# A change to a kernel

A Trainium2 kernel in raw Bass. Each change is traced through the code before it is run; then its result is given, and at the end why.

## The inputs

From the reference program:

~~~python
kernel_name = 'mk_decoder_postln_d4_seqx_r4_d8b339'
~~~

The reference program's inputs, by name, type and shape:

~~~text
x: float32 [2, 1024, 256]
ctx_1024: float32 [2, 77, 256]
mask_BxSxS2_ik1: int32 [2, 1024, 77]
mask_BxSxS2_if1: int32 [2, 1024, 77]
L0_attn_Wq: float32 [256, 256]
L0_attn_bq: float32 [256]
L0_attn_Wdown: float32 [256, 64]
L0_attn_bdown: float32 [64]
L0_attn_Wup: float32 [64, 512]
L0_attn_bup: float32 [512]
L0_attn_Wout: float32 [256, 256]
L0_attn_bout: float32 [256]
L0_xattn_Wq: float32 [256, 256]
L0_xattn_bq: float32 [256]
L0_xattn_Wk: float32 [256, 256]
L0_xattn_bk: float32 [256]
L0_xattn_Wv: float32 [256, 256]
L0_xattn_bv: float32 [256]
L0_xattn_Wo: float32 [256, 256]
L0_xattn_bo: float32 [256]
L0_ffn_w_gate: float32 [1024, 256]
L0_ffn_w_up: float32 [1024, 256]
L0_ffn_w_down: float32 [256, 1024]
L1_attn_wq: float32 [256, 256]
L1_attn_w_down: float32 [256, 128]
L1_attn_wk_up: float32 [128, 256]
L1_attn_wv_up: float32 [128, 256]
L1_attn_wo: float32 [256, 256]
L1_xattn_hW: float32 [256, 256]
L1_xattn_hb: float32 [256]
L1_xattn_cW: float32 [256, 256]
L1_xattn_cb: float32 [256]
L1_xattn_qW: float32 [256, 256]
L1_xattn_qb: float32 [256]
L1_xattn_kW: float32 [256, 256]
L1_xattn_kb: float32 [256]
L1_xattn_vW: float32 [256, 256]
L1_xattn_vb: float32 [256]
L1_xattn_oW: float32 [256, 256]
L1_xattn_ob: float32 [256]
L1_ffn_wr: float32 [256, 8]
L1_ffn_br: float32 [8]
L1_ffn_w1: float32 [8, 256, 1024]
L1_ffn_b1: float32 [8, 1024]
L1_ffn_w2: float32 [8, 1024, 256]
L1_ffn_b2: float32 [8, 256]
L2_attn_Wq: float32 [1024, 256]
L2_attn_Wk: float32 [1024, 256]
L2_attn_Wv: float32 [1024, 256]
L2_attn_Wo: float32 [256, 1024]
L2_attn_Wg: float32 [1024, 256]
L2_attn_Wog: float32 [1024, 256]
L2_attn_Wd: float32 [16, 256]
L2_attn_bd: float32 [16]
L2_attn_norm_w: float32 [1024]
L2_xattn_Wq: float32 [256, 256]
L2_xattn_bq: float32 [256]
L2_ffn_Wr: float32 [256, 8]
L2_ffn_W1: float32 [8, 256, 1024]
L2_ffn_W2: float32 [8, 1024, 256]
L3_attn_Wq: float32 [1024, 256]
L3_attn_Wk: float32 [1024, 256]
L3_attn_Wv: float32 [1024, 256]
L3_attn_Wo: float32 [256, 1024]
L3_attn_bo: float32 [256]
L3_xattn_Wq: float32 [256, 256]
L3_xattn_bq: float32 [256]
L3_xattn_Wk: float32 [256, 256]
L3_xattn_bk: float32 [256]
L3_xattn_Wv: float32 [256, 256]
L3_xattn_bv: float32 [256]
L3_xattn_Wo: float32 [256, 256]
L3_xattn_bo: float32 [256]
L3_ffn_w1: float32 [1024, 256]
L3_ffn_b1: float32 [1024]
L3_ffn_w2: float32 [256, 1024]
L3_ffn_b2: float32 [256]
~~~

## The kernel

This version passes the check below. Parts that the changes do not touch are left out, as marked.

~~~python
import math
from contextlib import ExitStack
import numpy as np
import concourse.bass as bass
from concourse import mybir
F32 = mybir.dt.float32
BF16 = mybir.dt.bfloat16
F16 = mybir.dt.float16
FP8 = mybir.dt.float8e4
I32 = mybir.dt.int32
ALU = mybir.AluOpType
ACT = mybir.ActivationFunctionType
X_AXIS = mybir.AxisListType.X
P = 128
B, T, D = 2, 1024, 256
N = B * T
KT = D // P
CW = 512
NCH = N // CW
S2 = 77
H = 16
DH = D // H
G = 4
NG = H // G
TT = T // P
# ... lines 26 to 28 left out
class Mem:
    def __init__(self, nc, name):
        self.nc, self.name, self.ctx, self.sems = nc, name, ExitStack(), []
# ... lines 32 to 38 left out
    def sb(self, name, shape, dt=F32):
        return self.ctx.enter_context(self.nc.sbuf_tensor(f"{self.name}_{name}", shape, dt))
    def ps(self, name, shape, dt=F32):
        return self.ctx.enter_context(self.nc.psum_tensor(f"{self.name}_{name}", shape, dt))
    def sem(self, name):
        self.sems.append(self.nc.alloc_semaphore(f"{self.name}_{name}"))
        return self.sems[-1]
def over(ap, n):
    return ap.unsqueeze(1).broadcast_to([ap.shape[0], n, ap.shape[1]])
def along(ap, n):
    return ap.unsqueeze(2).broadcast_to([ap.shape[0], ap.shape[1], n])
class Core:
    def __init__(self, nc, A):
        self.nc, self.A = nc, A
        sb = nc.alloc_sbuf_tensor
        self.xT = sb("xT", [P, KT, N], F32)
        self.yT = sb("yT", [P, KT, N], F32)
        self.x_tok = sb("x_tok", [P, N // P, D], F32)
        self.ident = sb("ident", [P, P], F32)
        self.mean_w = sb("mean_w", [P, P], F32)
# ... lines 59 to 76 stand in the diff
        self.tok_loaded = nc.alloc_semaphore("tok_loaded")
        self.ident_loaded = nc.alloc_semaphore("ident_loaded")
        self.loaded = nc.alloc_semaphore("core_loaded")
        self.ones_set = nc.alloc_semaphore("core_set")
def load_stage(nc, core):
    with nc.Block() as block:
        @block.vector
        def _(dve):
            nc.vector.memset(core.mean_w[:], 1.0 / D).then_inc(core.ones_set, 1)
            nc.vector.memset(core.eps[:], 1e-5).then_inc(core.ones_set, 1)
            nc.vector.memset(core.one[:], 1.0).then_inc(core.ones_set, 1)
# ... lines 88 to 97 stand in the diff
    weights = ExitStack()
    room = weights.enter_context(nc.sbuf_tensor("L1_attn_room", [P, 4096], F32))
    return v_all, weights, room, Early(nc, "L1_attn", A, {"wdown": tile(KT, P), "wq": tile(KT, 2 * D), "wv": tile(D), "wk": tile(2, D),
                                                          "cos": tile(T), "sin": tile(T)}, room=room)
def paged_attention_stage(nc, core, following, held, early):
    A = core.A
# ... lines 104 to 116 left out
    SHARE = {P: 4, 2 * P: 2}
    UNITS = [(tt, j, SHARE.get(width(tt, c), 1), c) for tt in range(TT) for c in range(tt * P // CW + 1)
# ... lines 119 to 121 left out
    parts_dram = [nc.dram_tensor(f"{name}_{n}_parts", (NP3, NI, G * DH, T), BF16, kind="Internal").ap() for n in "qk"]
    den_dram = nc.dram_tensor(f"{name}_den_dram", (G, T), F32, kind="Internal").ap()
    inv_dram = nc.dram_tensor(f"{name}_inv_dram", (G, T), F32, kind="Internal").ap()
    v_all, weights, _, early = early
    wq = early.tiles["wq"].rearrange("p k (r d) -> p k r d", r=2)
    wk, wv, wdown, cos, sin = [early.tiles[n] for n in ("wk", "wv", "wdown", "cos", "sin")]
    with held:
        with weights, Mem(nc, name + "_qkv") as m:
# ... lines 130 to 133 left out
            parts = m.sb("parts", [P, 2, NP3, T], BF16)
# ... lines 135 to 137 left out
            part_done = [m.sem(f"part{n}_done") for n in range(NP3)]
# ... lines 139 to 236 left out
        SLOTS = 3
        with Mem(nc, name) as m:
            Q = m.sb("Q", [P, SLOTS, G, T], BF16)
            K = m.sb("K", [P, SLOTS, G, T], BF16)
# ... lines 241 to 278 left out
            def _(sp):
# ... lines 280 to 283 left out
                def load(it):
                    par = it % SLOTS
                    for stack, which in ((Q, 0), (K, 1)):
                        for n, part in enumerate(PARTS[which]):
                            src = parts_dram[which][part:part + 1, it:it + 1, :, :].rearrange("c i (j d) t -> (c i d) j t", d=DH)
                            sp.dma_start(stack[n * DH:(n + 1) * DH, par, :, :], src).then_inc(stack_loaded[par], 16)
# ... lines 290 to 334 left out
            def _(pe):
# ... lines 336 to 343 left out
                for it in range(NI):
                    par = it % SLOTS
                    def values(n):
                        tc, gt = STEPS[n]
                        lo = max(0, gt * P - tc * CW)
# ... lines 349 to 357 left out
                    for n, (tc, gt) in enumerate(STEPS):
                        lo = max(0, gt * P - tc * CW)
# ... lines 360 to 393 left out
            def _(act):
                act.wait_ge(neg_turned, 1)
                nc.scalar.copy(negT[:], Tp[0:NP3 * G * TT, :]).then_inc(neg_copied, 1)
                for it in range(NI):
                    for e in range(NE):
                        tc, gt = STEPS[e // 2]
                        lo = max(0, gt * P - tc * CW)
# ... lines 401 to 490 left out
def head_mixing_stage(nc, core, early, room):
    A = core.A
# ... lines 493 to 497 left out
    with Mem(nc, "L0_attn") as m:
# ... lines 499 to 509 left out
        mixed = [m.sb("mixed0", [P, H, H, DH])[:], room[1][:].rearrange("p (a h d) -> p a h d", h=H, d=DH)]
        sc = [m.sb(f"sc{u}", [P, H, H]) for u in range(2)]
        mx = m.sb("mx", [P, H])
# ... lines 513 to 520 left out
        tail = Tail(m, core, [y_ps[:]], [x_ps[:]], 2, ((0, 1, 2, 3), (4, 5), (6, 7)))
# ... lines 522 to 528 left out
        ROOTS = {9: 0, 13: 1, 17: 2}
        TURNS = {11: (0,), 12: (1,), 13: (2,), 14: (3,), 15: (4,), 16: (5,)}
        AFTER = (6, 7)
        keys = lambda n: kv[n % 3][:, :, 0, :]
# ... lines 533 to 535 left out
        def _(sp):
# ... lines 537 to 545 left out
            for c in range(NCH):
                if c:
# ... lines 548 to 555 stand in the diff
        def _(pe):
            pe.wait_ge(loaded, ALL)
# ... lines 558 to 585 left out
            def turn(n):
# ... lines 587 to 589 left out
                of = o[n % 2][:].rearrange("p h d -> p (h d)")
# ... lines 591 to 712 left out
        def _(pool):
# ... lines 714 to 721 left out
            for n in range(NT_):
                products(n)
                if n % 4 == 1:
# ... lines 725 to 727 left out
                    nc.gpsimd.tensor_tensor(x, x, over(bout[:], 4), ALU.add).then_inc(biased, 1)
# ... lines 729 to 732 left out
def masked_heads_stage(nc, core, early, bit):
    A = core.A
# ... lines 735 to 739 left out
    F = H // J
    with Mem(nc, name) as m:
# ... lines 742 to 749 left out
        mx = m.sb("mx", [P, H])
# ... lines 751 to 758 left out
        tail = Tail(m, core, [x_ps[:, 0:KT, :].rearrange("p k n -> p (k n)").unsqueeze(1)], [x_ps[:, KT:2 * KT, :]], 1,
                    (tuple(range(8)), tuple(range(8, 12)), tuple(range(12, 16))))
        ROOTS = {9: 0, 13: 1, 17: 2}
# ... lines 762 to 767 left out
        block = m.ctx.enter_context(nc.Block())
# ... lines 769 to 775 stand in the diff
            for mt in range(KT):
# ... lines 777 to 794 left out
            def scores(n):
# ... lines 796 to 798 left out
                for mt in range(KT):
                    for j in range(J):
                        rows = slice(32 * j, 32 * j + 32)
# ... lines 802 to 899 left out
        def _(dve):
# ... lines 901 to 913 left out
            def softmax_in(n):
                t = s[n % 4]
                rows = t[:].rearrange("p j f k -> p (j f) k")
# ... lines 917 to 961 left out
def bit_ffn_stage(nc, core, weights, values, following):
    F = 1024
    FT = F // P
    NT_ = N // P
    QT = 4
    with Mem(nc, "L0_ffn") as m:
# ... lines 968 to 982 left out
        g_ps, u_ps, h_ps = m.ps("g_ps", [P, F]), m.ps("u_ps", [P, F]), m.ps("h_ps", [P, FT, P])
        y_ps, x_ps = m.ps("y_ps", [P, 2, D]), m.ps("x_ps", [P, KT, 2 * P])
        xq_ps = [h_ps[:, 4 * u:4 * u + 4, :].bitcast(BF16).rearrange("p a (b n) -> p (a b n)", b=2) for u in range(2)]
        tail = Tail(m, core, [y_ps[:]], [x_ps[:]], 2, ((0, 1, 2, 3), (4, 5), (6, 7)))
        ROOTS = {9: 0, 13: 1, 17: 2}
# ... lines 988 to 1187 left out
def float_ffn_stage(nc, core, early):
    F = 1024
    FT = F // P
# ... lines 1191 to 1193 left out
    UNITS = CW // (2 * P)
    with Mem(nc, "L3_ffn") as m:
# ... lines 1196 to 1201 left out
        tail = Tail(m, core, [y[:] for y in yq], [], 2, ((0, 1), (2, 3), (4, 5), (6,), (7,)))
        w2_ready, b2_ready, h_mm, hq_ready, out_mm, stored = [m.sem(n) for n in (
# ... lines 1204 to 1216 left out
        def _(pe):
# ... lines 1218 to 1226 left out
            def down(u):
                c, half = u // UNITS, u % UNITS
                pe.wait_ge(hq_ready, (c + 1) * FT)
                if u >= 2:
                    pe.wait_ge(tail.y_mm, u - 1)
# ... lines 1232 to 1247 left out
        def _(act):
            act.wait_ge(early.loaded, early.all)
            for c in range(NCH):
                for f in range(FT):
                    n = c * FT + f
                    act.wait_ge(h_mm, n + 1)
                    if c >= 2 and f == 0:
                        act.wait_ge(out_mm, (c - 1) * UNITS)
                    nc.scalar.activation(hq[c % 2][:, f, :], h_ps[n % 4][:], ACT.Relu, bias=b1[:, f:f + 1], saturate=False).then_inc(hq_ready, 1)
        @block.vector
        def _(dve):
# ... lines 1259 to 1262 left out
            for u in range(N // (2 * P)):
# ... lines 1264 to 1266 left out
                nc.vector.tensor_tensor(yq[u % 2][:], y_ps[u % 2][:], over(b2q[:], 2), ALU.add).then_inc(tail.y_mm, 1)
# ... lines 1268 to 1272 left out
            tail.norm(dve, 3)
# ... lines 1274 to 1280 stand in the diff
    most = max(t for _, _, t in order)
    groups = len(order)
    size = [t for _, _, t in order]
    before = [sum(size[:g]) for g in range(groups + 1)]
# ... lines 1285 to 1291 stand in the diff
        w2 = [x[:, KT * F:KT * F + FT * D].rearrange("p (k n) -> p k n", k=FT) for x in w]
        b1 = [x[:, KT * F + FT * D:KT * F + FT * D + FT] for x in w]
        b2 = [x[:, WW - D:WW] for x in w]
        xg = [m.sb(f"xg{u}", [P, most, D]) for u in range(2)]
# ... lines 1296 to 1302 stand in the diff
        tail = Tail(m, core, [], [h[:, r, :].rearrange("p (k n) -> p k n", k=KT) for h in h_ps for r in range(2)], 2,
# ... lines 1304 to 1344 stand in the diff
                        pe.wait_ge(sem["xg_copied"], k - 1)
                    for kt in range(KT):
                        ins = nc.tensor.transpose(t_ps[k % 2][:, kt, :], xg[u][:, t, kt * P:(kt + 1) * P], core.ident[:])
                    ins.then_inc(sem["xg_turned"], 1)
            def up(g):
                u = g % 2
                pe.wait_ge(w_loaded[u], 16 * (g // 2 + 1))
                pe.wait_ge(sem["xg_copied"], before[g + 1])
                for f in range(FT):
                    n = g * FT + f
                    if n >= 2:
                        pe.wait_ge(sem["act_done"], n - 1)
# ... lines 1357 to 1360 left out
                    ins.then_inc(sem["h_mm"], 1)
            def down(g):
                u = g % 2
                pe.wait_ge(sem["act_done"], (g + 1) * FT)
                for t in range(size[g]):
                    k = before[g] + t
                    if k >= 2:
                        pe.wait_ge(sem["y_copied"], k - 1)
                    for f in range(FT):
                        ins = nc.tensor.matmul(y_ps[k % 2][:], h[:, f, t * P:(t + 1) * P], w2[u][:, f, :], start=f == 0, stop=f == FT - 1)
                    ins.then_inc(sem["y_mm"], 1)
            turn(0)
            pe.wait_ge(keys.made, 1)
            pe.wait_ge(keys.kq_ready, 2)
# ... lines 1375 to 1382 left out
        def _(act):
            keys.copies(act, banks)
            for g in range(groups):
                n = size[g] * P
                act.wait_ge(w_loaded[g % 2], 16 * (g // 2 + 1))
                if g:
                    act.wait_ge(sem["y_mm"], before[g])
                for f in range(FT):
# ... lines 1391 to 1397 stand in the diff
            keys.sums(dve, banks)
            def turned(g):
                for t in range(size[g]):
                    k = before[g] + t
                    dve.wait_ge(sem["xg_turned"], k + 1)
                    nc.vector.tensor_copy(xgT[g % 2][:, :, t * P:(t + 1) * P], t_ps[k % 2][:]).then_inc(sem["xg_copied"], 1)
# ... lines 1404 to 1410 stand in the diff
                    nc.vector.tensor_tensor(yg[g % 2][:, t, :], y_ps[k % 2][:], b2[g % 2], ALU.add).then_inc(sem["y_copied"], 1)
            turned(0)
            for g in range(groups):
                if g + 1 < groups:
# ... lines 1415 to 1430 stand in the diff
                tail.statistics(dve, u)
# ... lines 1432 to 1436 left out
        def _(pool):
            def weights(g):
# ... lines 1439 to 1466 stand in the diff
def first_greatest(nc, step, src, first, mx, tmp, out):
    step(nc.vector.tensor_reduce(mx, src, X_AXIS, ALU.max))
    step(nc.vector.tensor_tensor(tmp, src, along(mx, E_), ALU.is_equal))
    step(nc.vector.tensor_tensor(tmp, tmp, over(first, NT), ALU.mult))
    step(nc.vector.tensor_reduce(mx, tmp, X_AXIS, ALU.max))
# ... lines 1472 to 1483 stand in the diff
        tmp, hot = m.sb("tmp", [P, NT, E_]), m.sb("hot", [P, NT, E_])
        mx = m.sb("mx", [P, NT])
# ... lines 1486 to 1488 left out
        ends = m.sb("ends", [P, 2, E_])
        base = m.sb("base", [P, 2])
        twice, after, unit, wrap, single_at, pair_at, shift, limit, start = [m.sb(n, [P, 1]) for n in (
            "twice", "after", "unit", "wrap", "single_at", "pair_at", "shift", "limit", "start")]
# ... lines 1493 to 1506 stand in the diff
            pe.wait_ge(hot_ready, 1)
            nc.tensor.transpose(t_ps[:, 0:P], hot[:].rearrange("p n e -> p (n e)"), core.ident[:]).then_inc(hot_turned, 1)
            pe.wait_ge(counted, 1)
            nc.tensor.matmul(c_ps[:, 0:1], w["same8"], cum[:, P - 1:P], start=True, stop=True)
            nc.tensor.matmul(c_ps[:, 1:2], w["earlier8"], cum[:, P - 1:P], start=True, stop=True).then_inc(totals_mm, 1)
            pe.wait_ge(units_ready, 1)
            for k in range(2):
                nc.tensor.matmul(e_ps[:, k * E_:(k + 1) * E_], counts[0:E_, k:k + 1].broadcast_to([E_, P]), w["upto"][0:E_, :], start=True, stop=True)
# ... lines 1515 to 1520 stand in the diff
            steps = [0]
            def step(ins):
                steps[0] += 1
                ins.then_inc(r_step, 1)
                dve.wait_ge(r_step, steps[0])
            dve.wait_ge(early.loaded, early.all)
            first_greatest(nc, step, core.scores[:], w["first"], mx[:], tmp[:], hot[:]).then_inc(hot_ready, 1)
# ... lines 1528 to 1533 left out
            V.tensor_tensor(counts[:, 1:2], counts[:, 1:2], counts[:, 0:1], ALU.subtract).then_inc(units_ready, 1)
# ... lines 1535 to 1558 left out
            left = owner[:, PAIRS:GROUPS1]
            step(V.tensor_tensor(left, left, alone[:], ALU.subtract))
            step(V.tensor_tensor(left, left, pair_left[:], ALU.mult))
            step(V.tensor_tensor(left, left, alone[:], ALU.add))
# ... lines 1563 to 1570 stand in the diff
    with Mem(nc, "L2_router") as m:
        pr, p2, tmp = m.sb("pr", [P, NT, E_]), m.sb("p2", [P, NT, E_]), m.sb("tmp", [P, NT, E_])
        hot1, hot2 = m.sb("hot1", [P, NT, E_]), m.sb("hot2", [P, NT, E_])
        mx = m.sb("mx", [P, NT])
        g, hit_all = m.sb("g", [P, N]), m.sb("hit_all", [P, N], BF16)
        gT, g2, hit, equal, rank, kept, gate, number = [m.sb(n, [P, P]) for n in ("gT", "g2", "hit", "equal", "rank", "kept", "gate", "number")]
        low, cand, digit = m.sb("low", [P, 1], I32), m.sb("cand", [P, 1], I32), m.sb("digit", [P, 1], I32)
# ... lines 1578 to 1584 stand in the diff
        r_step, g_ready, g2_turned, g_turned, g2_mm, rep_mm, counted, c_mm, tied, ties_mm, kept_counted, start_mm, gate_ready, numbered, stored, exp_in, exp_done = [m.sem(n) for n in (
            "r_step", "g_ready", "g2_turned", "g_turned", "g2_mm", "rep_mm", "counted", "c_mm", "tied", "ties_mm", "kept_counted", "start_mm", "gate_ready",
            "numbered", "stored", "exp_in", "exp_done")]
# ... lines 1588 to 1595 stand in the diff
            pe.wait_ge(g_ready, 1)
            nc.tensor.transpose(t_ps[:, 0:P], p2[:].rearrange("p n e -> p (n e)"), core.ident[:]).then_inc(g2_turned, 1)
            pe.wait_ge(g_turned, 1)
            for n in range(NT):
                rows = slice(n // 4 * 32, n // 4 * 32 + 32)
# ... lines 1601 to 1604 left out
            for d in range(len(SHIFTS)):
                pe.wait_ge(counted, d + 1)
                nc.tensor.matmul(c_ps[:, 0:1], w["same8"], enough[:], start=True, stop=True).then_inc(c_mm, 1)
            pe.wait_ge(tied, 2)
            nc.tensor.matmul(c_ps[:, 1:2], w["same8"], over_cap[:], start=True, stop=False)
            nc.tensor.matmul(c_ps[:, 1:2], w["earlier8"], ties[:], start=False, stop=True).then_inc(ties_mm, 1)
            pe.wait_ge(kept_counted, 1)
            nc.tensor.matmul(c_ps[:, 2:3], w["earlier8"], rank[:, P - 1:P], start=True, stop=True).then_inc(start_mm, 1)
            pe.wait_ge(gate_ready, 1)
# ... lines 1614 to 1619 stand in the diff
            nc.scalar.activation(pr[:], pr[:], ACT.Exp).then_inc(exp_done, 1)
        @block.vector
        def _(dve):
            steps = [0]
            def step(ins):
                steps[0] += 1
                ins.then_inc(r_step, 1)
                dve.wait_ge(r_step, steps[0])
# ... lines 1628 to 1631 left out
            V.tensor_tensor(pr[:], core.scores[:], along(mx[:], E_), ALU.subtract).then_inc(exp_in, 1)
# ... lines 1633 to 1649 left out
            for d, shift in enumerate(SHIFTS):
                step(V.tensor_tensor(cand[:], low[:], w["digits"][:, d:d + 1], ALU.bitwise_or))
                step(V.tensor_scalar(hit_all[:], g[:], cand[:].bitcast(F32), 0.0, ALU.is_ge, ALU.add, accum_out=cnt[:]))
                V.tensor_scalar(enough[:], cnt[:], float(CAP), None, ALU.is_ge).then_inc(counted, 1)
# ... lines 1654 to 1674 left out
            numbers = n_ps[:, 0:P].rearrange("p (n e) -> p n e", e=E_)
            gates = k_ps[:, 0:P].rearrange("p (n e) -> p n e", e=E_)
# ... lines 1677 to 1699 stand in the diff
CH = T // P
def pair_turns(eng, turn, lag):
    NI = B * NP
    def at(n):
# ... lines 1704 to 1716 left out
def past(eng, sem, n):
    if not (isinstance(n, int) and n <= 0):
        eng.wait_ge(sem, n)
# ... lines 1720 to 1723 left out
        (job, lead, _), t = earlier[-1]
        past(eng, read[job], t + lead + 1)
def gated_linear_attention_stage(nc, core):
    A = core.A
# ... lines 1728 to 1730 left out
    with Mem(nc, name) as m:
# ... lines 1732 to 1741 left out
        bc = [[m.sb(f"bc{n}_{j}", [P, CH, P]) for j in range(2)] for n in range(2)]
# ... lines 1743 to 1759 left out
        mm = {n: m.sem(f"{n}_mm") for n, _, _ in JOBS}
        read = {n: m.sem(f"{n}_read") for n, _, _ in JOBS}
        loaded, set_, wo_normed = m.sem("loaded"), m.sem("set"), m.sem("wo_normed")
# ... lines 1763 to 1770 left out
        tail = Tail(m, core, [y.rearrange("p (t d) -> p t d", d=D) for y in halves(X[0]) + halves(X[1])],
                    [t.rearrange("p (k n) -> p k n", k=KT) for t in halves(X[3]) + halves(X[2])], 2, ((0, 1, 2, 3), (4, 5), (6,), (7,)))
# ... lines 1773 to 1775 left out
        def _(sp):
            def weights(par, hp):
                sp.dma_start(w[par][:].rearrange("p k r n -> p (k r n)"),
                             A[f"{name}_w"][bass.ds(hp, 1), :, :].rearrange("o p n -> p (o n)")).then_inc(w_loaded[par], 16)
# ... lines 1780 to 1786 left out
            def load(par, b, hp):
                for j in range(2):
                    row = core.decays[bass.ds(hp * 2 + j, 1), b * T:(b + 1) * T]
                    sp.dma_start(bc[par][j][:].rearrange("p c n -> p (c n)"), row.broadcast_to([P, T])).then_inc(d_loaded[par], 16)
                    sp.dma_start(bp[par][DL * j:DL * j + DL, :], row.broadcast_to([DL, T])).then_inc(d_loaded[par], 16)
# ... lines 1792 to 1809 left out
        def _(pe):
# ... lines 1811 to 1816 left out
            def turn(n, half, par, b, has_next, has_this, has_last):
                for job, lead, xn in pair_jobs(JOBS, n):
# ... lines 1819 to 1851 left out
                    elif job == "s1":
                        buffer_read(pe, JOBS, read, n, JOBS.index(("s0", 0, BUF["s0"])), BUF["s0"])
                        pe.wait_ge(q_copied, n + 1)
                        for c in range(CH):
                            for j in range(2):
                                rows, cols = slice(DL * j, DL * j + DL), slice(c * P, (c + 1) * P)
# ... lines 1858 to 2032 left out
def first_order_attention_stage(nc, core):
    A = core.A
# ... lines 2035 to 2037 left out
    with Mem(nc, name) as m:
# ... lines 2039 to 2066 left out
        mm = {n: m.sem(f"{n}_mm") for n in ("q", "kv", "k", "s", "v", "norm", "v_part", "den", "small", "kt", "spread", "out", "over")}
# ... lines 2068 to 2075 left out
        tail = Tail(m, core, [y.rearrange("p (t d) -> p t d", d=D) for y in halves(X[2]) + halves(X[1])],
                    [t.rearrange("p (k n) -> p k n", k=KT) for t in halves(X[0]) + halves(X[3])], 2, ((0, 1, 2, 3), (4, 5), (6,), (7,)))
# ... lines 2078 to 2082 left out
        def _(sp):
            def weights(par, hp):
                sp.dma_start(w[par][:].rearrange("p k r n -> p (k r n)"),
                             A[f"{name}_w"][bass.ds(hp, 1), :, :].rearrange("o p n -> p (o n)")).then_inc(w_loaded[par], 16)
# ... lines 2087 to 2331 left out
    def __init__(self, m, core, ys, turned, per, batches):
        self.nc, self.core, self.ys, self.turned, self.per, self.batches = core.nc, core, ys, turned, per, batches
        tiles = N // P
        self.y = core.x_tok
        self.stats = m.sb("tail_stats", [P, tiles, 6])
        self.mv = m.sb("tail_mv", [P, tiles, 2])
        self.rstd = m.sb("tail_rstd", [P, tiles])
        (self.y_mm, self.y_added, self.counted, self.var_ready, self.rooted, self.inverted, self.normed, self.x_turned,
         self.x_copied) = [m.sem(f"tail_{n}") for n in ("y_mm", "y_added", "counted", "var_ready", "rooted", "inverted", "normed",
                                                        "x_turned", "x_copied")]
# ... lines 2342 to 2348 left out
    def add(self, dve, g, scale=None):
        nc, core = self.nc, self.core
# ... lines 2351 to 2371 left out
    def root(self, pool, b):
        lo, hi = self.of_batch(b)
        pool.wait_ge(self.var_ready, hi // self.per)
        self.nc.gpsimd.tensor_scalar(self.rstd[:, lo:hi], self.mv[:, lo:hi, 1], 1e-5, None, ALU.add).then_inc(self.inverted, 1)
        pool.wait_ge(self.inverted, b + 1)
        self.nc.gpsimd.tensor_tensor(self.rstd[:, lo:hi], self.rstd[:, lo:hi], self.core.minus_half[:, 0:hi - lo], ALU.pow).then_inc(self.rooted, 1)
    def norm(self, dve, b):
        nc, core = self.nc, self.core
        lo, hi = self.of_batch(b)
# ... lines 2381 to 2387 left out
        nc, core = self.nc, self.core
# ... lines 2389 to 2401 left out
    def __init__(self, nc, name, A, items, ctx=None, room=None):
        self.name, self.A = name, A
        self.tiles, used = {}, 0
        for n, (shape, dt) in items.items():
            if room is None:
                self.tiles[n] = ctx.enter_context(nc.sbuf_tensor(f"{name}_{n}", shape, dt))[:]
            else:
                size = math.prod(shape[1:])
                part = room[0:shape[0], used:used + size].bitcast(dt)
                self.tiles[n] = part.rearrange("p (a b) -> p a b", a=shape[1]) if len(shape) == 3 else part
                used += size
        self.loaded = nc.alloc_semaphore(f"{name}_early_loaded")
        self.all = 16 * len(items)
    def load(self, sp):
        for n, t in self.tiles.items():
            sp.dma_start(t, self.A[n if n in ("ctxT", "ident") else f"{self.name}_{n}"]).then_inc(self.loaded, 16)
# ... lines 2418 to 2422 left out
class BitWeights:
    def __init__(self, nc, ctx, A):
        self.nc, self.A = nc, A
        F = 1024
        self.w32 = [ctx.enter_context(nc.sbuf_tensor(f"L0_ffn_w32_{n}", [P, KT * F], F32)) for n in range(3)]
        self.sums = ctx.enter_context(nc.sbuf_tensor("L0_ffn_wabs", [P, 3], F32))
        self.loaded = [nc.alloc_semaphore(f"L0_ffn_w{n}_loaded") for n in range(3)]
        self.summed = nc.alloc_semaphore("L0_ffn_w_summed")
    def load(self, sp):
        for n, src in enumerate(("gw", "uw", "dw")):
            sp.dma_start(self.w32[n][:], self.A[f"L0_ffn_{src}"]).then_inc(self.loaded[n], 16)
    def sum(self, act, n, junk):
        act.wait_ge(self.loaded[n], 16)
        if n:
            act.wait_ge(self.summed, n)
        self.nc.scalar.activation(junk[:], self.w32[n][:], ACT.Abs, accum_out=self.sums[:, n:n + 1]).then_inc(self.summed, 1)
def context_early(core, name, A):
    mat, col, row = ([P, KT, D], F32), ([P, KT], F32), ([P, D], F32)
    items = {"ctxT": ([P, KT, B * S2], F32)}
# ... lines 2442 to 2448 left out
    return Early(core.nc, name, A, items, room=core.yT[:].rearrange("p k n -> p (k n)"))
class ContextKeys:
    def __init__(self, nc, ctx, name, early):
        self.nc, self.name, self.early = nc, name, early
        self.masked = name == "L3_xattn"
        CK = B * S2
        sb = lambda *a: ctx.enter_context(nc.sbuf_tensor(*a))
        self.kq, self.v = sb(f"{name}_kq", [P, KT, CK], F32), sb(f"{name}_v", [S2, B, D], F32)
        self.s_const = sb(f"{name}_s_const", [P, CK], F32)
        self.fill = sb(f"{name}_fill", [P, N // P, S2], F32) if self.masked else None
        (self.k_mm, self.k_ready, self.v_mm, self.v_ready, self.kq_mm, self.const_mm, self.kq_ready, self.vo_mm, self.keep_set,
         self.fill_set, self.made) = [nc.alloc_semaphore(f"{name}_keys_{n}") for n in (
             "k_mm", "k_ready", "v_mm", "v_ready", "kq_mm", "const_mm", "kq_ready", "vo_mm", "keep_set", "fill_set", "made")]
# ... lines 2462 to 2533 left out
def context_stage(nc, core, name, early=None, keys=None, following=None, router=None):
# ... lines 2535 to 2542 left out
    with Mem(nc, name) as m:
# ... lines 2544 to 2551 left out
        mx, den = m.sb("mx", [P, N // P]), m.sb("den", [P, N // P])
# ... lines 2553 to 2557 left out
        tail = Tail(m, core, [y[:] for y in y_ps], [x[:] for x in x_ps], 2, ((0, 1, 2, 3), (4, 5), (6, 7)))
# ... lines 2559 to 2672 left out
                        mm = nc.tensor.matmul(s_ps[0][:, n * E_:(n + 1) * E_], xT[:, kt, n * P:(n + 1) * P], router.tiles["wr"][:, kt, :],
                                              start=kt == 0, stop=kt == KT - 1)
# ... lines 2675 to 2725 left out
        def _(dve):
# ... lines 2727 to 2779 left out
            if router:
                dve.wait_ge(routed, N // (2 * P))
                r = s_ps[0][:, 0:NT * E_].rearrange("p (n e) -> p n e", e=E_)
                if name == "L1_xattn":
                    nc.vector.tensor_tensor(core.scores[:], r, over(router.tiles["br"], NT), ALU.add).then_inc(scored, 1)
# ... lines 2785 to 2790 left out
def build(nc, A, first=0, last=11):
    core = Core(nc, A)
    load_stage(nc, core)
    contexts = [context_early(core, f"L{n}_xattn", A) for n in (1, 2, 3)]
    keys, routers, held = [], [], ExitStack()
# ... lines 2796 to 2817 left out
    if first > 1:
# ... lines 2819 to 2825 stand in the diff
            routers += [router_early(nc, held, A, f"L{l}_router") for l in (1, 2)]
# ... lines 2827 to 2872 left out
def more_arrays(i, a):
    f = np.float32
    p_ = np.arange(P)
    F_ = 1024
    def bc(v):
        return np.ascontiguousarray(np.broadcast_to(v[None], (P,) + v.shape))
# ... lines 2879 to 2935 left out
    for l, w1, w2 in (("L1_ffn_", "w1", "w2"), ("L2_ffn_", "W1", "W2")):
        b1 = i[l + "b1"] if l + "b1" in i else np.zeros((E_, F_), f)
        b2 = i[l + "b2"] if l + "b2" in i else np.zeros((E_, D), f)
# ... lines 2939 to 2945 stand in the diff
    a["norm_of"] = (p_[:, None] // DL == np.arange(32) % 2).astype(f)
    a["later"] = bc((np.arange(32) > np.arange(CH)[:, None]).astype(f) * (np.arange(32) < CH))
    a["gather"] = (p_[:, None] % 32 == np.arange(CH)).astype(f)
    a["head_row"] = (p_ // DL == np.arange(2)[:, None]).astype(f)[None]
# ... lines 2950 to 2963 left out
def kernel(**inputs):
# ... lines 2965 to 2968 left out
    A = {k[3:]: nc.dram_tensor(k, v.shape, mybir.dt.from_np(v.dtype), kind="ExternalInput").ap() for k, v in arrays.items()}
    A["out"] = nc.dram_tensor("out_tok", (P, N // P, D), F32, kind="ExternalOutput").ap()
# ... lines 2971 to 2973 left out
~~~

## The check

Each version is built for the chip and then run in the instruction-level simulator with its race detector on. The run must end, and the outputs must be finite and agree with the reference within bounds. A version can fail by a data race, a semaphore race, a deadlock, NaN or inf, wrong values, a read of memory that it has not written, or a refusal by the build. The simulator fills memory that was never written with NaN and refuses most reads of bytes that still belong to an earlier tile.

## Change 1, to the kernel above

~~~diff
--- before.py
+++ after.py
@@ -59,18 +59,18 @@
         self.eps = sb("eps", [P, 1], F32)
         self.one = sb("one", [P, 1], F32)
         self.minus_half = sb("minus_half", [P, N // P], F32)
-        SLOTS, SPARE = N * 2 * 5 // 4, 2 * N
-        self.xg = nc.dram_tensor("slot_tokens", (SLOTS + SPARE, D), F32, kind="Internal").ap()
-        self.yg = nc.dram_tensor("slot_outputs", (SLOTS + SPARE, D), F32, kind="Internal").ap()
-        self.slots = sb("slots", [P, 2, N // P], mybir.dt.uint32)
+        SLOTS = N * 2 * 5 // 4
+        self.x_rows = nc.dram_tensor("token_rows", (N, D), F32, kind="Internal").ap()
+        self.outputs = nc.dram_tensor("token_outputs", (3 * N + SLOTS, D), F32, kind="Internal").ap()
+        self.takes = sb("takes", [P, SLOTS // P], mybir.dt.uint32)
+        self.puts = sb("puts", [P, SLOTS // P], mybir.dt.uint32)
         self.slot_gates = sb("slot_gates", [P, 2, N // P], F32)
         self.group_rows = sb("group_rows", [P, N // (2 * P) + 7], mybir.dt.uint32)
         self.part = sb("part", [P, 1], F32)
-        self.spare = sb("spare", [P, 2, N // P], F32)
-        self.zeroed_rows = self.xg[0:SLOTS, :], self.yg[SLOTS:SLOTS + SPARE, :]
         self.zero = sb("zero", [P, D], F32)
         self.scores = sb("scores", [P, N // P, 8], F32)
-        self.zeroed = nc.alloc_semaphore("slots_zeroed")
+        self.zeroed = nc.alloc_semaphore("outputs_zeroed")
+        self.x_stored = nc.alloc_semaphore("token_rows_stored")
         self.decays = nc.dram_tensor("decays", (H, N), F32, kind="Internal").ap()
         self.decay_tok = sb("decay_tok", [P, N // P, H], F32)
         self.x_loaded = nc.alloc_semaphore("x_loaded")
@@ -88,10 +88,11 @@
             nc.vector.memset(core.zero[:], 0.0).then_inc(core.ones_set, 1)
             nc.vector.memset(core.minus_half[:], -0.5).then_inc(core.ones_set, 1)
             dve.wait_ge(core.ones_set, 5)
-def clear_slots(core, sp):
-    for dram in core.zeroed_rows:
-        to = dram.rearrange("(s p) d -> p s d", p=P)
-        sp.dma_start(to, over(core.zero[:], to.shape[1])).then_inc(core.zeroed, 16)
+def clear_outputs(core, sp):
+    to = core.outputs[0:2 * N, :].rearrange("(s p) d -> p s d", p=P)
+    sp.dma_start(to, over(core.zero[:], to.shape[1])).then_inc(core.zeroed, 16)
+def store_tokens(core, sp):
+    sp.dma_start(core.x_rows.rearrange("(n p) d -> p n d", p=P), core.x_tok[:]).then_inc(core.x_stored, 16)
 def paged_early(nc, ctx, A):
     tile = lambda *s: ([P, *s], F32)
     v_all = ctx.enter_context(nc.sbuf_tensor("L1_attn_v_all", [P, B * 4, T // P, P], F32))
@@ -548,8 +549,7 @@
                     sp.wait_ge(core.tok_loaded, 16 * c)
                 sp.dma_start(core.x_tok[:, 4 * c:4 * c + 4, :], A["x_tok"][:, 4 * c:4 * c + 4, :]).then_inc(core.tok_loaded, 16)
             sp.dma_start(core.part[:], A["part"]).then_inc(core.loaded, 16)
-            sp.dma_start(core.spare[:], A["spare"]).then_inc(core.loaded, 16)
-            sp.wait_ge(core.loaded, 32)
+            sp.wait_ge(core.loaded, 16)
             for e in early:
                 e.load(sp)
         @block.tensor
@@ -769,7 +769,7 @@
         @block.sync
         def _(sp):
             bit.load(sp)
-            clear_slots(core, sp)
+            clear_outputs(core, sp)
         @block.tensor
         def _(pe):
             pe.wait_ge(early.loaded, early.all)
@@ -1274,7 +1274,7 @@
             tail.norm(dve, 4)
 E_ = 8
 NT = N // P
-def sparse_experts_stage(nc, core, name, func, choices, order, dynamic, keys):
+def sparse_experts_stage(nc, core, name, func, choices, order, dynamic, keys, first_row):
     A = core.A
     F = 1024
     FT = F // P
@@ -1285,7 +1285,7 @@
     S = most * P
     WW = A[f"{name}_w"].shape[-1]
     split = lambda n: [(lo, min(lo + CW, n)) for lo in range(0, n, CW)]
-    RING = 8
+    UNITS = NT // 2
     with Mem(nc, name) as m:
         w = [m.sb(f"w{u}", [P, WW]) for u in range(2)]
         w1 = [x[:, 0:KT * F].rearrange("p (k n) -> p k n", k=KT) for x in w]
@@ -1296,7 +1296,7 @@
         xgT = [m.sb(f"xgT{u}", [P, KT, S]) for u in range(2)]
         h = m.sb("h", [P, FT, S])
         yg = [m.sb(f"yg{u}", [P, most, D]) for u in range(2)]
-        got = m.sb("got", [P, RING, choices, D])
+        got = m.sb("got", [P, choices, NT, D])
         h_ps = [m.ps(f"h_ps{n}", [P, 2, CW]) for n in range(2)]
         y_ps = [m.ps(f"y_ps{n}", [P, D]) for n in range(2)]
         t_ps = [m.ps(f"t_ps{n}", [P, KT, P]) for n in range(2)]
@@ -1304,41 +1304,39 @@
                     ((0, 1, 2, 3), (4, 5), (6,), (7,)))
         keys.room(m)
         banks = [h[:, r, :] for h in h_ps for r in range(2)]
-        ROOTS = {11: (0,), 15: (1, 2, 3)}
-        sem = {n: m.sem(n) for n in ("scattered", "xg_turned", "xg_copied", "h_mm", "act_done", "y_mm", "y_copied", "mixed", "first_mixed")}
-        gathered = [m.sem(f"gathered{r}") for r in range(RING)]
+        sem = {n: m.sem(n) for n in ("xg_turned", "xg_copied", "h_mm", "act_done", "y_mm", "y_copied", "mixed", "first_mixed")}
+        gathered = [m.sem(f"gathered{u}") for u in range(UNITS)]
         w_loaded = [m.sem(f"w{u}_loaded") for u in range(2)]
         xg_loaded = [m.sem(f"xg{u}_loaded") for u in range(2)]
         y_stored = [m.sem(f"y{u}_stored") for u in range(2)]
         block = m.ctx.enter_context(nc.Block())
-        def rows(dram, g):
-            _, lo, t = order[g]
-            return dram[lo:lo + t * P, :].rearrange("(s p) d -> p s d", p=P)
+        same_parity = lambda g: sum(size[g % 2:g + 1:2])
+        def fetch(eng, u, c):
+            lo = first_row + c * N + 2 * u * P
+            eng.dma_start(got[:, c, 2 * u:2 * u + 2, :], core.outputs[lo:lo + 2 * P, :].rearrange("(n p) d -> p n d", p=P)).then_inc(gathered[u], 16)
+        def all_put(eng):
+            for g in (groups - 2, groups - 1):
+                eng.wait_ge(y_stored[g % 2], 16 * same_parity(g))
         @block.sync
         def _(sp):
-            def load(g):
-                sp.dma_start(xg[g % 2][:, 0:size[g], :], rows(core.xg, g)).then_inc(xg_loaded[g % 2], 16)
             def weights(g):
                 if not dynamic:
                     n = order[g][0]
                     sp.dma_start(w[g % 2][:], A[f"{name}_w"][n * P:(n + 1) * P, :]).then_inc(w_loaded[g % 2], 16)
             for u in range(2):
                 weights(u)
-            sp.wait_ge(sem["scattered"], 16 * choices * NT)
-            for u in range(2):
-                load(u)
-            for g in range(groups):
-                sp.wait_ge(sem["y_copied"], before[g + 1])
-                sp.dma_start(rows(core.yg, g), yg[g % 2][:, 0:size[g], :]).then_inc(y_stored[g % 2], 16)
-                if g + 2 < groups:
-                    weights(g + 2)
-                    load(g + 2)
+            for g in range(2, groups):
+                sp.wait_ge(sem["y_copied"], before[g - 1])
+                weights(g)
+            all_put(sp)
+            for u in range(UNITS):
+                fetch(sp, u, 0)
         @block.tensor
         def _(pe):
             keys.products(pe, banks)
             def turn(g):
                 u = g % 2
-                pe.wait_ge(xg_loaded[u], 16 * (g // 2 + 1))
+                pe.wait_ge(xg_loaded[u], 16 * same_parity(g))
                 for t in range(size[g]):
                     k = before[g] + t
                     if k >= 2:
@@ -1391,7 +1389,11 @@
                     act.wait_ge(sem["h_mm"], g * FT + f + 1)
                     nc.scalar.activation(h[:, f, 0:n], h_ps[f % 2][:].rearrange("p c n -> p (c n)")[:, 0:n], func,
                                          bias=b1[g % 2][:, f:f + 1]).then_inc(sem["act_done"], 1)
-            for u in range(NT // 2):
+            if choices == 2:
+                all_put(act)
+                for u in range(UNITS):
+                    fetch(act, u, 1)
+            for u in range(UNITS):
                 tail.copy(act, u)
         @block.vector
         def _(dve):
@@ -1404,7 +1406,7 @@
             def biased(g):
                 dve.wait_ge(w_loaded[g % 2], 16 * (g // 2 + 1))
                 if g >= 2:
-                    dve.wait_ge(y_stored[g % 2], 16 * (g // 2))
+                    dve.wait_ge(y_stored[g % 2], 16 * same_parity(g - 2))
                 for t in range(size[g]):
                     k = before[g] + t
                     dve.wait_ge(sem["y_mm"], k + 1)
@@ -1415,16 +1417,15 @@
                     turned(g + 1)
                 biased(g)
             def mix(n):
-                r = n % RING
-                dve.wait_ge(gathered[r], 16 * choices * (n // RING + 1))
                 x = core.x_tok[:, n, :]
-                ins = nc.vector.scalar_tensor_tensor(x, got[:, r, 0, :], core.slot_gates[:, 0, n:n + 1], x, ALU.mult, ALU.add)
+                ins = nc.vector.scalar_tensor_tensor(x, got[:, 0, n, :], core.slot_gates[:, 0, n:n + 1], x, ALU.mult, ALU.add)
                 if choices == 2:
                     ins.then_inc(sem["first_mixed"], 1)
                     dve.wait_ge(sem["first_mixed"], n + 1)
-                    ins = nc.vector.scalar_tensor_tensor(x, got[:, r, 1, :], core.slot_gates[:, 1, n:n + 1], x, ALU.mult, ALU.add)
+                    ins = nc.vector.scalar_tensor_tensor(x, got[:, 1, n, :], core.slot_gates[:, 1, n:n + 1], x, ALU.mult, ALU.add)
                 ins.then_inc(sem["mixed"], 1)
-            for u in range(NT // 2):
+            for u in range(UNITS):
+                dve.wait_ge(gathered[u], 16 * choices)
                 for n in tail.tiles(u):
                     mix(n)
                 dve.wait_ge(sem["mixed"], 2 * u + 2)
@@ -1439,28 +1440,29 @@
                 n = order[g][0]
                 at = bass.IndirectOffsetOnAxis(core.group_rows[:, n:n + 1], 0)
                 nc.gpsimd.indirect_dma_start(w[g % 2][:], None, A[f"{name}_w"], at).then_inc(w_loaded[g % 2], 16)
-            if dynamic:
-                weights(0)
-                weights(1)
-            for n in range(NT):
-                for c in range(choices):
-                    at = bass.IndirectOffsetOnAxis(core.slots[:, c, n:n + 1], 0)
-                    nc.gpsimd.indirect_dma_start(core.xg, at, core.x_tok[:, n, :], None).then_inc(sem["scattered"], 16)
-            if dynamic:
-                for g in range(2, groups):
-                    pool.wait_ge(sem["y_copied"], before[g - 1])
+            def take(g):
+                for t in range(size[g]):
+                    at = bass.IndirectOffsetOnAxis(core.takes[:, order[g][1] // P + t:order[g][1] // P + t + 1], 0)
+                    nc.gpsimd.indirect_dma_start(xg[g % 2][:, t, :], None, core.x_rows, at).then_inc(xg_loaded[g % 2], 16)
+            def put(g, t):
+                pool.wait_ge(sem["y_copied"], before[g] + t + 1)
+                at = bass.IndirectOffsetOnAxis(core.puts[:, order[g][1] // P + t:order[g][1] // P + t + 1], 0)
+                nc.gpsimd.indirect_dma_start(core.outputs, at, yg[g % 2][:, t, :], None).then_inc(y_stored[g % 2], 16)
+            pool.wait_ge(core.x_stored, 16 * choices)
+            for g in range(2):
+                if dynamic:
                     weights(g)
-            for u in range(2):
-                pool.wait_ge(y_stored[u], 16 * ((groups + 1 - u) // 2))
-            outputs = core.yg[0:before[groups] * P, :] if choices == 1 else core.yg
-            for n in range(NT):
-                if n >= RING:
-                    pool.wait_ge(sem["mixed"], n - RING + 1)
-                for c in range(choices):
-                    at = bass.IndirectOffsetOnAxis(core.slots[:, c, n:n + 1], 0)
-                    nc.gpsimd.indirect_dma_start(got[:, n % RING, c, :], None, outputs, at).then_inc(gathered[n % RING], 16)
-                for b in ROOTS.get(n, ()):
-                    tail.root(pool, b)
+                take(g)
+            for g in range(groups):
+                if g + 2 < groups:
+                    pool.wait_ge(sem["xg_turned"], before[g + 1])
+                    take(g + 2)
+                for t in range(size[g]):
+                    put(g, t)
+                if dynamic and g + 2 < groups:
+                    weights(g + 2)
+            for b in range(len(tail.batches)):
+                tail.root(pool, b)
 PAIRS, SINGLES = N // (2 * P), E_ - 1
 GROUPS1 = PAIRS + SINGLES
 CAP = N * 2 * 5 // 4 // E_
@@ -1472,12 +1474,54 @@
     return nc.vector.tensor_tensor(out, tmp, along(mx, E_), ALU.is_equal)
 def router_early(nc, ctx, A, name):
     tile = lambda *s: ([P, *s], F32)
-    items = {"wr": tile(KT, E_), "first": tile(E_), "same8": tile(P), "earlier8": tile(P)}
+    choices, groups = (1, 2 * PAIRS + SINGLES) if name == "L1_router" else (2, E_ * CAP // P)
+    items = {"column": tile(P), "tile_no": tile(choices * NT), "unused": tile(groups), "wr": tile(KT, E_), "first": tile(E_), "same8": tile(P), "earlier8": tile(P)}
     if name == "L1_router":
         items |= {"br": tile(E_), "lower8": tile(P), "upto": tile(E_), "unit_steps": tile(16), "load_no": tile(GROUPS1), "unit_no": tile(SINGLES)}
     else:
         items |= {"digits": ([P, len(SHIFTS)], I32), "base": tile(1), "copies": tile(4, P)}
     return Early(nc, name, A, items, ctx=ctx)
+class SlotTokens:
+    def __init__(self, m, core, w, name, choices, groups, first_row):
+        self.nc, self.core, self.w, self.name, self.G, self.K, self.first_row = core.nc, core, w, name, groups, choices * NT, first_row
+        K, G = self.K, groups
+        self.slots, self.part_i = m.sb("slots", [P, K], I32), m.sb("slot_parts_i", [P, 2, K], I32)
+        self.parts = m.sb("slot_parts", [P, 2, K])
+        self.at_row = m.sb("at_row", [P, K, P], BF16)
+        self.at_column = m.sb("at_column", [P, K, G])
+        self.named = m.sb("named", [P, K, 2, G], BF16)
+        self.where, self.again, self.blank = m.sb("where", [P, G]), m.sb("again", [P, G]), m.sb("blank", [P, G])
+        self.named_set, self.rows_set, self.tokens_mm = m.sem("named_set"), m.sem("rows_set"), m.sem("tokens_mm")
+    def vector(self, dve, step, slot):
+        V, w, K, G = self.nc.vector, self.w, self.K, self.G
+        step(V.tensor_scalar(self.slots[:], slot, -1.0, None, ALU.add))
+        step(V.tensor_scalar(self.part_i[:, 0, :], self.slots[:], 7, None, ALU.logical_shift_right))
+        step(V.tensor_scalar(self.part_i[:, 1, :], self.slots[:], P - 1, None, ALU.bitwise_and))
+        step(V.tensor_copy(self.parts[:], self.part_i[:]))
+        step(V.tensor_tensor(self.at_column[:], over(w["column"][:, 0:G], K), along(self.parts[:, 0, :], G), ALU.is_equal))
+        V.tensor_tensor(self.named[:, :, 0, :], self.at_column[:], along(w["tile_no"], G), ALU.mult).then_inc(self.named_set, 1)
+        V.tensor_scalar(self.named[:, :, 1, :], self.at_column[:], self.core.part[:], None, ALU.mult).then_inc(self.named_set, 1)
+        for c in range(K // 8):
+            of = slice(8 * c, 8 * c + 8)
+            V.tensor_tensor(self.at_row[:, of, :], over(w["column"], 8), along(self.parts[:, 1, of], P), ALU.is_equal).then_inc(self.rows_set, 1)
+    def tensor(self, pe, ps):
+        pe.wait_ge(self.named_set, 2)
+        for k in range(self.K):
+            if k % 8 == 0:
+                pe.wait_ge(self.rows_set, k // 8 + 1)
+            mm = self.nc.tensor.matmul(ps[:, 0:2 * self.G], self.at_row[:, k, :], self.named[:, k, :, :].rearrange("p a g -> p (a g)"),
+                                       start=k == 0, stop=k == self.K - 1)
+        mm.then_inc(self.tokens_mm, 1)
+    def tables(self, dve, step, ps):
+        V, core, G = self.nc.vector, self.core, self.G
+        dve.wait_ge(self.tokens_mm, 1)
+        step(V.tensor_copy(self.where[:], ps[:, G:2 * G]))
+        step(V.scalar_tensor_tensor(self.blank[:], ps[:, 0:G], 0.0, self.w["unused"], ALU.is_equal, ALU.mult))
+        step(V.tensor_scalar(self.again[:], ps[:, 0:G], NT + 0.5, float(N), ALU.is_ge, ALU.mult))
+        step(V.scalar_tensor_tensor(self.where[:], ps[:, 0:G], float(P), self.where[:], ALU.mult, ALU.add))
+        step(V.scalar_tensor_tensor(core.puts[:, 0:G], self.where[:], float(self.first_row - P), self.blank[:], ALU.add, ALU.add))
+        step(V.scalar_tensor_tensor(self.where[:], self.where[:], -float(P), self.again[:], ALU.add, ALU.subtract))
+        step(V.tensor_scalar(core.takes[:, 0:G], self.where[:], 0.0, None, ALU.max))
 def top1_router_stage(nc, core, following, early):
     w = early.tiles
     with Mem(nc, "L1_router") as m:
@@ -1493,14 +1537,16 @@
         past_ = m.sb("past", [P, GROUPS1, E_ - 1])
         past_s = m.sb("past_s", [P, SINGLES, E_ - 1])
         owner, alone, at, pair_left = m.sb("owner", [P, GROUPS1]), m.sb("alone", [P, SINGLES]), m.sb("at", [P, SINGLES]), m.sb("pair_left", [P, SINGLES])
+        tokens = SlotTokens(m, core, w, "L1_router", 1, 2 * PAIRS + SINGLES, 2 * N)
+        i_ps = m.ps("i_ps", [P, CW])
         t_ps, c_ps, e_ps = m.ps("t_ps", [P, CW]), m.ps("c_ps", [P, CW]), m.ps("e_ps", [P, CW])
         hot_ready, hot_turned, counted, totals_mm, units_ready, bases_mm, numbered, slots_mm, r_step = [m.sem(n) for n in (
             "hot_ready", "hot_turned", "counted", "totals_mm", "units_ready", "bases_mm", "numbered", "slots_mm", "r_step")]
         block = m.ctx.enter_context(nc.Block())
         @block.sync
         def _(sp):
+            store_tokens(core, sp)
             following.load(sp)
-            sp.wait_ge(core.zeroed, 32)
         @block.tensor
         def _(pe):
             pe.wait_ge(early.loaded, early.all)
@@ -1515,6 +1561,7 @@
             nc.tensor.matmul(e_ps[:, 2 * E_:2 * E_ + 2], w["lower8"], counts[:], start=True, stop=True).then_inc(bases_mm, 1)
             pe.wait_ge(numbered, 1)
             nc.tensor.transpose(t_ps[:, P:2 * P], number[:], core.ident[:]).then_inc(slots_mm, 1)
+            tokens.tensor(pe, i_ps)
         @block.vector
         def _(dve):
             V = nc.vector
@@ -1563,8 +1610,9 @@
             step(V.tensor_scalar(core.group_rows[:], owner[:], float(P), core.part[:], ALU.mult, ALU.add))
             dve.wait_ge(slots_mm, 1)
             step(V.tensor_reduce(mx[:], t_ps[:, P:2 * P].rearrange("p (n e) -> p n e", e=E_), X_AXIS, ALU.max))
-            step(V.tensor_scalar(core.slots[:, 0, :], mx[:], -1.0, None, ALU.add))
+            tokens.vector(dve, step, mx[:])
             step(V.memset(core.slot_gates[:, 0, :], 1.0))
+            tokens.tables(dve, step, i_ps)
 SHIFTS = [26, 22, 18, 14, 10, 6, 2, 0]
 def top2_router_stage(nc, core, following, early):
     w = early.tiles
@@ -1578,7 +1626,7 @@
         cnt, enough, over_cap, ties, room, start = [m.sb(n, [P, 1]) for n in ("cnt", "enough", "over_cap", "ties", "room", "start")]
         total = m.sb("total", [P, NT])
         slot = m.sb("slot", [P, 2, NT])
-        spare_at = m.sb("spare_at", [P, 2, NT])
+        tokens = SlotTokens(m, core, w, "L2_router", 2, E_ * CAP // P, 0)
         t_ps, c_ps = m.ps("t_ps", [P, CW]), m.ps("c_ps", [P, CW])
         g_ps = m.ps("g_ps", [P, N])
         n_ps, k_ps = m.ps("n_ps", [P, CW]), m.ps("k_ps", [P, CW])
@@ -1588,8 +1636,9 @@
         block = m.ctx.enter_context(nc.Block())
         @block.sync
         def _(sp):
+            store_tokens(core, sp)
             following.load(sp)
-            sp.wait_ge(core.zeroed, 32)
+            sp.wait_ge(core.zeroed, 16)
         @block.tensor
         def _(pe):
             pe.wait_ge(early.loaded, early.all)
@@ -1614,6 +1663,7 @@
             nc.tensor.transpose(k_ps[:, 0:P], gate[:], core.ident[:])
             pe.wait_ge(numbered, 1)
             nc.tensor.transpose(n_ps[:, 0:P], number[:], core.ident[:]).then_inc(stored, 1)
+            tokens.tensor(pe, g_ps)
         @block.scalar
         def _(act):
             act.wait_ge(exp_in, 1)
@@ -1677,23 +1727,22 @@
             step(V.tensor_reduce(slot[:, 0, :], numbers, X_AXIS, ALU.max))
             step(V.tensor_reduce(total[:], numbers, X_AXIS, ALU.add))
             step(V.tensor_tensor(slot[:, 1, :], total[:], slot[:, 0, :], ALU.subtract))
-            step(V.scalar_tensor_tensor(spare_at[:], slot[:], 0.0, core.spare[:], ALU.is_equal, ALU.mult))
-            step(V.tensor_tensor(slot[:], slot[:], spare_at[:], ALU.add))
-            step(V.tensor_scalar(core.slots[:], slot[:], -1.0, None, ALU.add))
+            tokens.vector(dve, step, slot[:].rearrange("p c n -> p (c n)"))
             step(V.tensor_tensor(tmp[:], numbers, along(slot[:, 0, :], E_), ALU.is_equal))
             step(V.tensor_tensor(hot1[:], gates, tmp[:], ALU.mult))
             step(V.tensor_reduce(core.slot_gates[:, 0, :], hot1[:], X_AXIS, ALU.add))
             step(V.tensor_tensor(hot2[:], gates, hot1[:], ALU.subtract))
             step(V.tensor_reduce(core.slot_gates[:, 1, :], hot2[:], X_AXIS, ALU.add))
+            tokens.tables(dve, step, g_ps)
 def top1_experts_stage(nc, core, keys, router):
     top1_router_stage(nc, core, keys.early, router)
     pair = lambda j: (j, 2 * P * j, 2)
     single = lambda j: (PAIRS + j, P * (2 * PAIRS + j), 1)
     order = [x for j in range(SINGLES) for x in (pair(j), single(j))] + [pair(PAIRS - 1)]
-    sparse_experts_stage(nc, core, "L1_ffn", ACT.Gelu, 1, order, True, keys)
+    sparse_experts_stage(nc, core, "L1_ffn", ACT.Gelu, 1, order, True, keys, 2 * N)
 def top2_experts_stage(nc, core, keys, router):
     top2_router_stage(nc, core, keys.early, router)
-    sparse_experts_stage(nc, core, "L2_ffn", ACT.Relu, 2, [(e, CAP * e, CAP // P) for e in range(E_)], False, keys)
+    sparse_experts_stage(nc, core, "L2_ffn", ACT.Relu, 2, [(e, CAP * e, CAP // P) for e in range(E_)], False, keys, 0)
 HL = 16
 DL = 64
 NP = HL * DL // P
@@ -2819,7 +2868,7 @@
         with nc.Block() as block:
             @block.sync
             def _(sp):
-                clear_slots(core, sp)
+                clear_outputs(core, sp)
     for n in range(first, last + 1):
         if n == KEYS_FROM:
             keys += [ContextKeys(nc, held, f"L{l}_xattn", contexts[l - 1]) for l in (2, 3)]
@@ -2939,7 +2988,10 @@
         a[l + "w"] = np.concatenate([np.concatenate([_tiles(i[l + w1][e]).reshape(P, -1), _tiles(i[l + w2][e]).reshape(P, -1),
                                                      _cols(b1[e]), bc(b2[e])], 1) for e in range(E_)], 0)
     a["part"] = p_[:, None].astype(f)
-    a["spare"] = (N * 2 * 5 // 4 + 1 + p_[:, None] + np.arange(2 * NT) * P).astype(f).reshape(P, 2, NT)
+    for l, groups, free, choices in (("L1_router_", 2 * PAIRS + SINGLES, N, 1), ("L2_router_", E_ * CAP // P, 3 * N, 2)):
+        a[l + "column"] = bc(p_.astype(f))
+        a[l + "tile_no"] = bc(1 + np.arange(choices * NT).astype(f))
+        a[l + "unused"] = (free + P + p_[:, None] + P * np.arange(groups)).astype(f)
     a["same64"] = (p_[:, None] // DL == p_ // DL).astype(f)
     a["tri_mul"] = (p_[:, None] <= p_).astype(f)
     a["tri_add"] = np.where(p_[:, None] <= p_, 0, MASKED).astype(f)
~~~

### Trace

1. The diff, in order.
- Core: `xg`, `yg`, `slots`, `spare` go. `x_rows` (N, D), `outputs` (3N+SLOTS, D), `takes`/`puts` [P, 40] and `x_stored` arrive.
- `clear_outputs` zeroes rows 0:2N (one DMA, 16). `store_tokens` is new.
- L0: the `spare` load goes and `core.loaded` is waited at 16.
- Experts: `got` becomes [P, choices, 16, D], with 8 `gathered` semaphores. `take`/`put` are indirect on Pool; `fetch` is plain on sync and scalar; weights, waits and roots are regrouped.
- Routers: `column`, `tile_no`, `unused`, class `SlotTokens`, `i_ps` in L1, `g_ps` reused in L2. The `zeroed` wait is dropped in L1 and is 16 in L2.
- Host arrays and the `first > 1` path follow.

2. Constants: N=2048, NT=16, CAP=640, SLOTS=5120. L1 has G=23, K=16; L2 has G=40, K=32. `column[:, 0:G]`, `tile_no` [P, K] and `unused` [P, G] match the host shapes. `Early.load` looks up `L1_router_column`, the key that the host loop writes. `core.loaded` now has one load ahead of its wait, so 16 is right.

3. Slot decoding. `slots = slot - 1`. Slot 300 gives 299: `>> 7` is 2 and `& 127` is 43. The old layout "(s p)" puts slot 299 at tile 2, partition 43, the same place. An unassigned choice gives -1: the logical shift gives 33554431, which equals no column in 0..39, so its `named` rows are zero; `& 127` gives 127, where `at_row` is one against a zero row. Harmless. Integer bit operations on VectorE pass raw bits per the Trainium skill's page on DVE scalar operands, so the I32 shift and mask are meaningful; `tensor_copy` to F32 precedes the comparison.

4. The matmul. lhsT `at_row[:, k, :]` is [P, 128], rhs is [P, 2G], 46 or 80 columns, both BF16. Output row r, column g sums `tile_no` over the token owning slot 128g+r, and column G+g sums its partition number. Tile numbers reach 32 and partitions 127, exact in bf16; one term per cell is nonzero. `start` on k=0 and `stop` on the last keep one accumulation group.

5. Are the PE's operands complete? Both `named` writes increment `named_set`, awaited at 2. Each eight-tile `at_row` write increments `rows_set`, awaited at k//8+1; k=0 needs 1, k=24 needs 4, and K//8=4. `at_column` and `parts` are behind `step`, which waits on completion. In L2, `g_ps[:, 0:80]` reuses a bank: does VectorE still read it? `named_set` increments only after VectorE has produced the numbers, and producing them uses the digit search on `g`. The lines that copy out of `g_ps` are left out, but they feed that search and are on the same chain. L1 now names four PSUM tiles of one bank each; L2 stays at 4+4=8.

6. Tables, for L2, token tile 3, partition 10, choice 1: k=19, tile_no=20. `where` = 20*128+10 = 2570. `puts` = 2570-128 = 2442 = 2048+3*128+10, correct. `again` = 2048 since 20 >= 16.5; `takes` = 2570-128-2048 = 394 = 3*128+10, correct. Empty slot: `where`=0, `puts` = -128+6144+128+p+128g, at most 6144+5119 = 11263, the last row of 11264. `takes` = max(-128, 0) = 0, a written row. L1: `puts` starts at 4096 for tokens; empty slots use 4096-128+2048+128+p+128g, from 6144 up. No row is named twice within one scatter, as the DMA page of the Trainium skill requires. `where` is updated in place with stepped instructions, and `puts` reads it before the second update.

7. Gathering `xg`. `take(g)` issues size[g] DMAs of 16; L1 order sizes are 2,1,2,1,...,2. `same_parity(0)`=2, `same_parity(2)`=4, last g=14: 16. PE waits 32, 64, ..., 256 for the even groups. `take(2)` waits `xg_turned >= before[1]`=2, so group 0 has been read; group 2's increments cannot meet the wait of group 0, which PE passed before turning. `pool.wait_ge(core.x_stored, 16 * choices)`: L1 needs 16 and L2 needs 32, one store per router. `x_rows` is rewritten in L2 after every L1 take was awaited by PE.

8. Scattering `yg`. `put(g,t)` waits `y_copied >= before[g]+t+1`. VectorE in `biased(2)` waits 16*`same_parity(0)`=32, both puts of group 0. `all_put` waits groups 13 and 14: 16*7=112 and 16*16=256 for L1, every put of each parity. For L2, 16*20=320 on both. No later increments exist.

9. Can Pool deadlock? Order: takes 0 and 1; then take 2, put 0, weights 2; take 3, put 1, and so on. take 2 needs turn 0 only. put 0 needs down(0), which may follow turn(1), whose take is issued. put g needs `biased(g)`, which waits for puts g-2, already issued. up(g+1) needs weights(g+1), issued after put(g-1). Part of the PE loop is left out. `weights(g+2)` overwrites `w[g%2]` after all of group g's `y_copied`; the `b2`, `w2` and `b1` readers precede it. For L2, sync waits `before[g-1]`, which for g=2 is group 0 complete.

10. Fetch and mix. `fetch(sp,u,0)` and `fetch(act,u,1)` both add to `gathered[u]`; VectorE waits for 32, the full sum. `got` is written once, so there is no reuse. `mix` overwrites `x_tok`: is the store to `x_rows` done? Pool awaited it before any take, puts follow, and the fetches follow the puts. Roots now run after all puts; batches 0..3 in order keep `inverted >= b+1`.

11. Who writes every fetched row? L1 rows 4096..6143: each token has exactly one slot and 23 tiles have room. L2 dropped choices read rows 0..4095 from `clear_outputs`; the L2 router's sync waits 16 before its block ends.

12. Does L1 scatter race with the clear, now that its wait is gone? `clear_outputs` touches 0..4095, L1 tokens 4096..6143, empties from 6144. The bytes are disjoint. Yet `indirect_dma_start(core.outputs, at, ...)` names the whole tensor as destination. If the detector charged the whole tensor, the clear on the sync queue would touch the same bytes, and no wait on `core.zeroed` now stands between them. The earlier code issued many scatters onto all of `core.xg` without waits between them, which fits row-wise treatment, though they share one queue. This remains an open risk.

13. Space in the L2 experts: `w` 34880, `xg` 10240, `xgT` 10240, `h` 20480, `yg` 10240, `got` 32768, together 118848 bytes. The large core buffers take about 53 KB, and keys and router tiles roughly 20 KB. That is about 192 KB against the roughly 208 KiB usable on the SBUF page. In the L2 router, `at_row` 8192, `at_column` 5120 and `named` 5120 appear where no weights are resident.

14. Weighing. Indices, counts and reuse close. The riskiest new access is the L1 scatter into `outputs` beside an unawaited clear; `first_row` = 2 * N against `core.outputs[0:2 * N, :]` separates the bytes. The forecast is a pass, with a reported DRAM race as the main alternative.

Verdict before the run: it passes the check (chance of passing: 77 in 100).

### Result

The version passed the check. It also gave the right result on a Trainium2 chip.

## Why change 1 passed

A near version deadlocked:

~~~text
DeadlockException: Deadlock detected!
simulate(): machine quiescent with 5 timeline(s) still parked — deadlock:
  The program has branches, so an instruction said to be still to come may never run.
  Core 0: SP is stuck at I-97 (DMACopy, kernel.py:2466): core_loaded (Sem105) is 16 and must be >= 32. Everything found on this core that adds to it has run; SP I-95 (DMACopy, kernel.py:551) is the last in program order.
[cut]
~~~

From that version to this one:

~~~diff
--- before.py
+++ after.py
@@ -550,5 +550,5 @@
                 sp.dma_start(core.x_tok[:, 4 * c:4 * c + 4, :], A["x_tok"][:, 4 * c:4 * c + 4, :]).then_inc(core.tok_loaded, 16)
             sp.dma_start(core.part[:], A["part"]).then_inc(core.loaded, 16)
-            sp.wait_ge(core.loaded, 32)
+            sp.wait_ge(core.loaded, 16)
             for e in early:
                 e.load(sp)
~~~

The change removes the load of `core.spare`, and with it one increment of 16 on `core.loaded`. Before the wait only `sp.dma_start(core.part[:], A["part"]).then_inc(core.loaded, 16)` is left. The version holds because the wait drops with it, to `sp.wait_ge(core.loaded, 16)`.

The near version kept `sp.wait_ge(core.loaded, 32)`. Its message says that `core_loaded` is 16 and must be >= 32, that everything found that adds to it has run, and that SP I-95, the `part` load, is the last such instruction. SP is stuck at I-97, a DMACopy, likely the first load of `for e in early: e.load(sp)`. All five timelines are parked.

The rule comes from the code and the message: a wait can pass only if the increments that can reach it add up to its value. The Trainium skill adds that a DMA raises its semaphore by 16, so one load gives 16.

The larger rewrite keeps its own counts: `16 * same_parity(g)` matches one increment per tile in `take` and `put`, and `16 * choices` matches the stores and fetches.

The trace in hindsight. Step 2 decided it: "`core.loaded` now has one load ahead of its wait, so 16 is right". Steps 7, 8 and 10 close other new counts; recounted, 32 to 256 for the even groups in L1, 112 and 256, 320 for both parities in L2, and 32 on `gathered` hold. Step 5 (copies out of `g_ps`) and step 9 (the PE loop) rest partly on left-out lines, and the keys and router total in step 13 is an estimate. The pass settles for the checker the doubt of step 12 about the L1 scatters beside the clear, and the space total, since the kernel built. The correct result on the chip is one run's outcome and proves no ordering there.

To carry over. When a change removes a DMA that increments a shared semaphore, recount every wait on that semaphore from the increments left ahead of it, even if the removed tensor itself is no longer read.
